# A change to a kernel

A Trainium2 kernel in raw Bass. Each change is traced through the code before it is run; then its result is given, and at the end why.

## The inputs

The reference program's inputs, by name, type and shape:

~~~text
x: float32 [4096, 512]
adj: float32 [4096, 4096]
L0_gnn_Wq: float32 [512, 512]
L0_gnn_bq: float32 [512]
L0_gnn_Wk: float32 [512, 512]
L0_gnn_bk: float32 [512]
L0_gnn_Wv: float32 [512, 512]
L0_gnn_bv: float32 [512]
L1_gnn_W1: float32 [512, 128]
L1_gnn_b1: float32 [128]
L1_gnn_W2: float32 [128, 512]
L1_gnn_b2: float32 [512]
~~~

## The kernel

This version passes the check below. Parts that the changes do not touch are left out, as marked.

~~~python
import math
from contextlib import ExitStack
import concourse.bass as bass
from concourse import mybir
F32 = mybir.dt.float32
F16 = mybir.dt.float16
BF16 = mybir.dt.bfloat16
U32 = mybir.dt.uint32
ALU = mybir.AluOpType
ACT = mybir.ActivationFunctionType
AX = mybir.AxisListType.X
ALL_MAX = bass.bass_isa.ReduceOp.max
P = 128
N, D, F = 4096, 512, 128
KD = D // P
NT = N // P
BANK = 512
XG = 4
IW = 256
IT = IW // P
NI = N // IW
NB = N // IW
NS = NI * NB
RING = 20
LAG = NB + 2
EXP_LAG = LAG - 1
STAGE = 3
ADJ_RING = 2
U_BANKS = 2 * IT
EPS = 1e-5
TOP = 2.0 ** 13
TINY = 2.0 ** -40
EXP_BITS = 0x7F800000
LOGIT = 0.5 / math.sqrt(D)
P_UP = 2.0 ** 12
X1_UP = 2.0 ** 10
Y_DOWN = 2.0 ** -18
X1_RING = 8
Y_FIRST = NS + 1
CW = 2 * IW
NC = N // CW
UNITS = NC * NB
UNIT = 2 * IT * IW
RAW_RING = 6
SLOTS = 33
Z_RING = 2
O_RING = 4
TW = CW // P
ORDER = [list(range(NC)), list(range(NC))[::-1]]
EARLY = 14
Y_LAST = (5, 9)
OUT_AT = 1
O_AT = (3, 6, 9, 12)
def unit_plan():
    units, loads, slot_of = [], [], {}
    free = [(0, slot) for slot in range(SLOTS)]
    for conv in range(2):
        for k, ic in enumerate(ORDER[conv]):
            for b in range(NB):
                n = len(units)
                load = None
                if conv == 0 or (ic, b) not in slot_of:
                    after, slot_of[ic, b] = free.pop(0)
                    load = len(loads)
                    loads.append((ic, b, slot_of[ic, b], after))
                units.append((conv, k, ic, b, load))
                if conv or n < UNITS - SLOTS:
                    free.append((n + 1, slot_of.pop((ic, b))))
    split_at = [[] for _ in units]
    for conv, first, end, start in ((0, EARLY, UNITS, 0), (1, UNITS, len(loads), 2)):
        for load in range(first, end):
            split_at[UNITS * conv + start + (load - first) * (UNITS - 1 - start) // (end - first)].append(load)
    own = {u[4]: n for n, u in enumerate(units)}
    for n, ls in enumerate(split_at):
        assert all(loads[l][3] <= n and own[l] >= n for l in ls)
    return units, loads, split_at
def gnn_program(nc, x, adj, wq, bq, wk, bk, wv, bv, w1, b1, w2, b2, out, x1_dram, g_dram, at_dram):
    with ExitStack() as ctx:
        def sb(name, shape, dt):
            return ctx.enter_context(nc.sbuf_tensor(name, shape, dt))
        def sem(name):
            return ctx.enter_context(nc.semaphore(name))
# ... lines 83 to 91 left out
        den = sb("den", [P, BANK], F32)
# ... lines 93 to 102 left out
        b1_c = sb("b1_c", [P, 1], F32)
# ... lines 104 to 106 left out
        mv = sb("mv", [P, IT, 2], F32)
        veps = sb("veps", [P, IT], F32)
        rstd = sb("rstd", [P, IT], F32)
        h_max = sb("h_max", [P, NC], F32)
        names = ["m0", "m1", "m2", "m3", "st_m", "st_wv", "st_w1", "st_gb", "mx_m", "mx_wv", "mx_w1", "mx_gb",
                 "e_m", "e_wv", "e_w1", "s_m", "s_wv", "s_w1", "mx_bv", "st_x", "mx_x", "e_x", "s_x", "k_g", "k_v",
                 "bound", "e_v", "s_v", "e_g", "s_g", "k_gs", "k_u", "k_l", "c0", "t0", "t1", "st_a", "mx_a",
                 "e_a", "s_a", "inv_h", "e_h", "s_h", "inv_z", "minus_half"]
        sc = sb("sc", [P, len(names)], F32)
        col = {name: sc[:, i:i + 1] for i, name in enumerate(names)}
        def cols(first, last):
            return sc[:, names.index(first):names.index(last) + 1]
        def flat(ap):
            return ap.rearrange("p a b -> p (a b)")
        def xt_block(part, k, tile, width=P):
            return xT[:, part, k * N + tile * P:k * N + tile * P + width]
        xt_tiles = [xT[:, part, :].rearrange("p (k n) -> p k n", k=KD) for part in range(2)]
# ... lines 124 to 137 left out
        hT = xt_f32[:, 0:N]
# ... lines 139 to 145 left out
        split = [flat(gT[:, :, :])[:, 2 * UNIT * i:2 * UNIT * (i + 1)] for i in range(2)]
# ... lines 147 to 151 left out
        split = [a.rearrange("p (two n) -> p two n", two=2) for a in split]
        assert len(split) == SLOTS
        h_hl = y_hl
        ht_place = [hT[:, D * i:D * (i + 1)] for i in range(8)]
        z_f, o_row, w2_s, b2_row = ht_place[0:2], ht_place[2:6], ht_place[6], ht_place[7]
        x1_res = [rest[:, D * i:D * (i + 1)] for i in range(O_RING)]
        bank = [ctx.enter_context(nc.psum_tensor(f"bank{i}", [P, BANK], F32)) for i in range(8)]
# ... lines 159 to 162 left out
        acc_bank = bank[4:6]
        ht_bank = bank[0:3]
        o_bank = [bank[6], bank[7], bank[3]]
        d_small, d_wq, d_wk, d_wv, d_w1, d_late, d_x1 = (
            sem(s) for s in ("d_small", "d_wq", "d_wk", "d_wv", "d_w1", "d_late", "d_x1"))
# ... lines 168 to 175 left out
        d_res = [sem(f"d_res{i}") for i in range(O_RING)]
        d_out = [sem(f"d_out{i}") for i in range(O_RING)]
        p_pre, p_xt, p_v, p_g, p_at, p_qk, p_mt, p_mr, p_pv, p_den, p_x1t, p_y, p_unit, p_ht, p_o = (
            sem("p_" + s) for s in "pre xt v g at qk mt mr pv den x1t y unit ht o".split())
        a_pre, a_xt, a_v, a_gf, a_g, a_at, a_exp, a_p, a_mr, a_w1, a_x1t, a_y, a_unit, a_h, a_ht, a_z = (
            sem("a_" + s) for s in "pre xt v gf g at exp p mr w1 x1t y unit h ht z".split())
        v_st, v_sc, v_sx, v_pre, v_xt, v_c, v_vf, v_v, v_g, v_add, v_run, v_fold, v_diag, v_sub, v_p, v_abs = (
            sem("v_" + s) for s in "st sc sx pre xt c vf v g add run fold diag sub p abs".split())
        v_r, v_var, v_x1, v_w1, v_x1t, v_y, v_sa, v_scales, v_unit, v_h, v_ht, v_or, v_ovar, v_o, v_chain = (
            sem("v_" + s) for s in "r var x1 w1 x1t y sa scales unit h ht or ovar o chain".split())
        g_id, g_ar, g_den, g_rstd, g_res, g_orstd = (sem("g_" + s) for s in "id ar den rstd res orstd".split())
        units, loads, split_at = unit_plan()
        block = ctx.enter_context(nc.Block())
        @block.sync
        def _(sp):
            sp.dma_start(bq_c[:, :], bq.rearrange("(p k) -> p k", k=KD)).then_inc(d_small, 16)
            sp.dma_start(bk_c[:, :], bk.rearrange("(p k) -> p k", k=KD)).then_inc(d_small, 16)
            sp.dma_start(b1_c[:, :], b1.rearrange("(p o) -> p o", o=1)).then_inc(d_small, 16)
            sp.dma_start(wq_raw, wq.rearrange("(p k) d -> p k d", k=KD)).then_inc(d_wq, 16)
            sp.dma_start(wk_raw, wk.rearrange("(p k) d -> p k d", k=KD)).then_inc(d_wk, 16)
            sp.dma_start(bv_row, bv.rearrange("(o d) -> o d", o=1).broadcast_to([P, D])).then_inc(d_small, 16)
            sp.dma_start(w1_stat, w1.rearrange("(p k) f -> p (k f)", k=KD)).then_inc(d_small, 16)
            sp.dma_start(wv_raw, wv.rearrange("(k p) d -> p k d", p=P)).then_inc(d_wv, 16)
# ... lines 199 to 201 left out
            def load_adj(q):
                i, b = divmod(2 * q, NB)
                sp.dma_start(adj_in[:, q % ADJ_RING, :, :],
                             adj[IW * i:IW * (i + 1), IW * b:IW * (b + 2)].rearrange("(t p) c -> p t c", p=P)
                             ).then_inc(d_adj[q % ADJ_RING], 16)
            def load_gt(i):
                sp.dma_start(gT[:, i % 2, :], g_dram[i]).then_inc(d_gt[i % 2], 16)
# ... lines 209 to 230 left out
            def load_raw(l):
                ic, b = loads[l][:2]
                if l >= RAW_RING:
                    sp.wait_ge(a_unit, l - RAW_RING + 1)
                    sp.wait_ge(v_unit, l - RAW_RING + 1)
                sp.dma_start(raw[l % RAW_RING].rearrange("p (i c) -> p i c", i=2),
                             at_dram.rearrange("(c i b) p n -> c b p i n", i=2, b=NB)[ic, b]
                             ).then_inc(d_raw[l % RAW_RING], 16)
            def load_x1(t):
                if t >= X1_RING:
                    sp.wait_ge(p_x1t, t - X1_RING + 1)
                sp.dma_start(x1_in[t % X1_RING], x1_dram[P * t:P * (t + 1), :]).then_inc(d_x1in[t % X1_RING], 16)
            x1_loads = 0
            for s in range(NS + LAG + 4):
# ... lines 245 to 273 left out
                if s > Y_FIRST:
                    for _ in range(2):
                        if x1_loads < NT - 2 and (x1_loads < NT - 4 or s >= NS + 7):
                            load_x1(x1_loads)
                            x1_loads += 1
            sp.wait_ge(v_x1, NI)
            sp.dma_start(x1_chunks[NI - 1], xr[:, :, :]).then_inc(d_x1, 16)
            for l in range(RAW_RING + EARLY, len(loads)):
                if l == UNITS + RAW_RING + NC:
                    sp.wait_ge(p_ht, NC)
                    sp.dma_start(w2_s, w2[:, :]).then_inc(d_late, 16)
                    sp.dma_start(b2_row, b2.rearrange("(o d) -> o d", o=1).broadcast_to([P, D])).then_inc(d_late, 16)
                load_raw(l)
        @block.tensor
        def _(pe):
            def product(dst, pairs):
                for i, (ah, al, bh, bl) in enumerate(pairs):
                    pe.matmul(dst, ah, bh, start=(i == 0), stop=False)
                    pe.matmul(dst, ah, bl, start=False, stop=False)
                    last = pe.matmul(dst, al, bh, start=False, stop=(i == len(pairs) - 1))
                return last
            def accumulate(dst, pairs):
                for i, (a, b) in enumerate(pairs):
                    last = pe.matmul(dst, a, b, start=(i == 0), stop=(i == len(pairs) - 1))
                return last
# ... lines 299 to 322 left out
            def x_transpose(t):
                pe.wait_ge(d_x[t // XG], 16)
                if t >= 2:
                    pe.wait_ge(a_xt, t - 1)
                    pe.wait_ge(v_xt, t - 1)
                for k in range(KD):
                    last = pe.transpose(xt_bank[t % 2][:, P * k:P * (k + 1)], xv[:, t, P * k:P * (k + 1)], ident[:, :])
                last.then_inc(p_xt, 1)
# ... lines 331 to 353 left out
            def adj_transpose(s):
                q = s // 2
                pe.wait_ge(d_adj[q % ADJ_RING], 16 * (q // ADJ_RING + 1))
                if s >= 1:
                    pe.wait_ge(a_at, s)
                for jj in range(IT):
                    for t in range(IT):
                        c = IW * (s % 2) + P * jj
                        last = pe.transpose(a_bank[:, IW * jj + P * t:IW * jj + P * (t + 1)],
                                            adj_in[:, q % ADJ_RING, t, c:c + P], ident[:, :])
                last.then_inc(p_at, 1)
            def logits(s):
                i, b = divmod(s, NB)
                if b == 0:
                    pe.wait_ge(d_gt[i % 2], 16 * (i // 2 + 1))
                if s >= 2:
                    pe.wait_ge(v_add, s - 1)
                g = gT[:, i % 2, :].rearrange("p (two k n) -> p two k n", two=2, k=KD)
                for jj in range(IT):
                    last = product(s_bank[s % 2][:, IW * jj:IW * (jj + 1)],
                                   [(xt_block(0, k, IT * b + jj), xt_block(1, k, IT * b + jj), g[:, 0, k, :], g[:, 1, k, :])
                                    for k in range(KD)])
                last.then_inc(p_qk, 1)
            def max_transpose(i):
                pe.wait_ge(v_fold, i + 1)
                if i >= 2:
                    pe.wait_ge(v_r, IT * (i - 1))
                for t in range(IT):
                    last = pe.transpose(misc[:, P * t:P * (t + 1)], fold[:, P * t:P * (t + 1)], ident[:, :])
                last.then_inc(p_mt, 1)
            def max_to_row(i):
                pe.wait_ge(v_diag, i + 1)
                pe.matmul(misc[:, 0:IW], ones[:, :], fold[:, :], start=True, stop=True).then_inc(p_mr, 1)
# ... lines 387 to 406 left out
            def denominators(i):
                pe.wait_ge(g_den, NB * (i + 1))
                pe.wait_ge(a_mr, min(i + 2, NI))
                for t in range(IT):
                    last = accumulate(misc[:, t:t + 1], [(den[:, IW * jj + P * t:IW * jj + P * (t + 1)], ones[:, 0:1])
                                                         for jj in range(IT)])
                last.then_inc(p_den, 1)
# ... lines 414 to 460 left out
                    denominators(j - 2)
            def h_transpose(g):
                pe.wait_ge(v_h, g + 1)
                if g >= 3:
                    pe.wait_ge(a_ht, g - 2)
                    pe.wait_ge(v_ht, g - 2)
                for i in range(TW):
                    last = pe.transpose(ht_bank[g % 3][:, P * i:P * (i + 1)],
                                        hT[:, CW * g + P * i:CW * g + P * (i + 1)], ident[:, :])
                last.then_inc(p_ht, 1)
            def o_rows(n):
                k, i = divmod(n, TW)
                if i == 0:
                    pe.wait_ge(a_z, k + 1)
                if n >= 3:
                    pe.wait_ge(v_or, n - 2)
                pe.matmul(o_bank[n % 3][:, :], z_f[k % Z_RING][:, P * i:P * (i + 1)], w2_s, start=True, stop=True).then_inc(p_o, 1)
            pe.wait_ge(a_y, NT // 2 - 1)
            pe.wait_ge(v_y, NT // 2 - 1)
            pe.wait_ge(v_r, NT - IT)
            unit_split = {(ic, b): split[slot] for ic, b, slot, _ in loads[:UNITS]}
            for conv, k, ic, b, load in units:
# ... lines 483 to 487 left out
                if n == 0:
# ... lines 489 to 493 left out
                    if b == NB - 1:
                        pe.wait_ge(a_y, NT // 2)
                        pe.wait_ge(v_y, NT // 2)
                if b == 0 and 2 <= n <= NC + 1:
                    pe.wait_ge(a_h, n - 1)
                if b == 0 and n > NC + 1:
                    pe.wait_ge(a_z, n - NC - 1)
                if conv == 1 and k == 0 and b == 0:
                    for g in range(3):
                        h_transpose(g)
                if conv == 1 and k == 0 and b % 2 == 0:
                    if b // 2 + 3 < NC:
                        h_transpose(b // 2 + 3)
                    pe.wait_ge(a_ht, b // 2 + 1)
                    pe.wait_ge(v_ht, b // 2 + 1)
                dst = acc_bank[n % 2][:, :].rearrange("p (i c) -> p i c", i=2)
                rhs = [unit_split[ic, b][:, part, :].rearrange("p (i j c) -> p i j c", i=2, j=IT) for part in range(2)]
                lhs = (y_hl, h_hl)[conv]
                for jj in range(IT):
# ... lines 513 to 515 left out
                    pe.matmul(dst, wh, rl, start=False, stop=False)
                    last = pe.matmul(dst, wl, rh, start=False, stop=(b == NB - 1 and jj == IT - 1))
                last.then_inc(p_unit, 1)
                if conv == 1 and k >= 1 and b in O_AT:
                    if k == 1 and b == O_AT[0]:
                        pe.wait_ge(d_late, 32)
                        pe.wait_ge(v_r, NT)
                    o_rows(TW * (k - 1) + O_AT.index(b))
            for n in range(NT - TW, NT):
                o_rows(n)
        @block.scalar
        def _(act):
# ... lines 528 to 534 left out
            def xt_hi(t):
                act.wait_ge(p_xt, t + 1)
                act.activation(xt_tiles[0][:, :, P * t:P * (t + 1)], xt_bank[t % 2][:, :].rearrange("p (k n) -> p k n", k=KD),
                               ACT.Identity, scale=col["s_x"]).then_inc(a_xt, 1)
# ... lines 539 to 566 left out
            def x1_hi(t):
                act.wait_ge(p_x1t, t + 1)
                if t >= 2:
                    act.wait_ge(p_y, t // 2)
                act.activation(x1T[t % 2][:, 0, :], bank[t % 2][:, :], ACT.Copy, scale=X1_UP).then_inc(a_x1t, 1)
            def y_hi(n):
                act.wait_ge(p_y, n + 1)
                act.activation(y_hl[:, 0, 2 * n:2 * n + 2, :], a_bank[:, 0:2 * F].rearrange("p (t f) -> p t f", f=F),
                               ACT.Copy, scale=Y_DOWN).then_inc(a_y, 1)
            def h_out(n):
                act.wait_ge(p_unit, NB * (n + 1))
                act.activation(hT[:, CW * n:CW * (n + 1)], acc_bank[n % 2][:, :], ACT.Relu, bias=b1_c[:, :],
                               scale=col["inv_h"]).then_inc(a_h, 1)
            def z_out(n):
                act.wait_ge(p_unit, NB * (NC + n + 1))
                if n >= Z_RING:
                    act.wait_ge(p_o, TW * (n - Z_RING + 1))
                act.activation(z_f[n % Z_RING], acc_bank[n % 2][:, :], ACT.Copy, scale=col["inv_z"]).then_inc(a_z, 1)
            def unit_hi(load):
                _, _, slot, after = loads[load]
                if load == 0:
                    act.wait_ge(v_sa, 1)
                act.wait_ge(d_raw[load % RAW_RING], 16 * (load // RAW_RING + 1))
                if 4 <= load < 4 + RING // 2:
                    last = NS - RING + 2 * (load - 4) + 2
# ... lines 592 to 601 left out
            for s in range(NS + LAG):
                if s < NS:
# ... lines 604 to 607 left out
                    elif s == 0:
                        act.wait_ge(v_g, NT // XG * KD)
                        act.wait_ge(v_c, NT)
                    act.activation(stage[:, s % STAGE, :], a_bank[:, :], ACT.Copy).then_inc(a_at, 1)
                e = s - EXP_LAG
                if 0 <= e < NS:
                    act.wait_ge(v_sub, e + 1)
                    p = ring[:, e % RING, :]
                    act.activation(p, p, ACT.Exp, scale=2.0).then_inc(a_exp, 1)
                    if e >= 2:
                        act.wait_ge(p_pv, e - 1)
                    act.wait_ge(a_exp, e + 1)
                    act.activation(pT[:, e % 2, 0, :], p, ACT.Copy, scale=P_UP).then_inc(a_p, 1)
                j, b = divmod(s, NB)
                if b == 0 and 1 <= j <= NI:
                    act.wait_ge(p_mr, j)
                    if j >= 2:
                        act.wait_ge(v_sub, NB * (j - 1))
                    act.activation(max_row[:, :], misc[:, 0:IW], ACT.Copy).then_inc(a_mr, 1)
                if s == NS:
                    act.wait_ge(d_w1, 16)
                    act.activation(w1_hl[:, 0, :, :].rearrange("p k f -> p (k f)"), w1_raw, ACT.Identity,
                                   scale=col["s_w1"]).then_inc(a_w1, 1)
                y = s - Y_FIRST
                if 0 < y < NT // 2:
                    y_hi(y - 1)
                if 0 <= y < NT // 2 - 1:
                    x1_hi(2 * y)
                    x1_hi(2 * y + 1)
                if s >= NS + LAG - EARLY:
                    unit_hi(s - (NS + LAG - EARLY))
            for n, (conv, k, ic, b, _) in enumerate(units):
# ... lines 640 to 645 left out
                    y_hi(NT // 2 - 1)
                if conv == 1 and k == 0 and b == 0:
                    h_out(NC - 1)
                    for g in range(NC):
                        act.wait_ge(p_ht, g + 1)
                        act.activation(h_hl[:, 0, TW * g:TW * (g + 1), :], ht_bank[g % 3][:, :].rearrange("p (t f) -> p t f", f=F),
                                       ACT.Copy).then_inc(a_ht, 1)
                elif b == OUT_AT and k >= 1:
                    (h_out, z_out)[conv](k - 1)
            z_out(NC - 1)
        @block.vector
        def _(dve):
            chained = [0]
            def link(ins):
                chained[0] += 1
                ins.then_inc(v_chain, 1)
                dve.wait_ge(v_chain, chained[0])
            def abs_max(dst, src):
                return dve.tensor_reduce(dst, src, AX, ALU.max, apply_absolute_value=True)
            def power(dst, src):
                link(dve.tensor_scalar(dst, src, TINY, None, ALU.max))
                link(dve.tensor_scalar(dst.bitcast(U32), dst.bitcast(U32), EXP_BITS, None, ALU.bitwise_and))
            def scale_of(dst, power_of):
                link(dve.reciprocal(dst, power_of))
                link(dve.tensor_scalar(dst, dst, TOP, None, ALU.mult))
            def minus_hi(dst, src, scale, hi):
                return dve.scalar_tensor_tensor(dst, src, scale, hi, ALU.mult, ALU.subtract)
            def group_max(i):
                dve.wait_ge(d_x[i], 16)
                link(abs_max(x_max[:, i:i + 1], flat(xv[:, XG * i:XG * (i + 1), :])))
# ... lines 676 to 726 left out
            def xt_lo(t):
                dve.wait_ge(a_xt, t + 1)
                minus_hi(xt_tiles[1][:, :, P * t:P * (t + 1)], xt_bank[t % 2][:, :].rearrange("p (k n) -> p k n", k=KD),
                         col["s_x"], xt_tiles[0][:, :, P * t:P * (t + 1)]).then_inc(v_xt, 1)
            def g_lo(n):
                dve.wait_ge(a_g, n + 1)
                hi, lo = (g_out[n // KD % 2][:, part, n % KD, :] for part in range(2))
                dve.tensor_tensor(lo, g_row[n % 2], hi, ALU.subtract).then_inc(v_g, 1)
# ... lines 735 to 740 left out
                dve.tensor_tensor_reduce(unused, xv[:, t, :], c_row, 1.0, 0.0, ALU.mult, ALU.add, col["t0"]).then_inc(v_c, 1)
                dve.wait_ge(v_c, t + 1)
                link(dve.tensor_scalar(c_all[:, t:t + 1], col["t0"], col["c0"], LOGIT, ALU.add, ALU.mult))
# ... lines 744 to 755 left out
            def halves(ap):
                return ap.rearrange("p (j i) -> p j i", j=IT)
            def subtract_max(e):
                if e % NB == 0:
                    dve.wait_ge(a_mr, e // NB + 1)
                    dve.wait_ge(v_run, e + NB)
                p = ring[:, e % RING, :]
                dve.tensor_tensor(halves(p), halves(p), max_row[:, :].unsqueeze(1).broadcast_to([P, IT, IW]),
                                  ALU.subtract).then_inc(v_sub, 1)
            def add_adj(s):
                dve.wait_ge(p_qk, s + 1)
                dve.wait_ge(a_at, s + 1)
                if s >= RING:
                    dve.wait_ge(a_p, s - RING + 1)
                    dve.wait_ge(v_p, s - RING + 1)
                    dve.wait_ge(g_den, s - RING + 1)
                elif s == 0:
                    for i in range(2):
                        dve.wait_ge(d_gout[i], 32 * (NT // XG // 2))
                dve.scalar_tensor_tensor(ring[:, s % RING, :], s_bank[s % 2][:, :], col["k_l"], stage[:, s % STAGE, :],
                                         ALU.mult, ALU.add).then_inc(v_add, 1)
            def running_max(s):
                dve.wait_ge(v_add, s + 1)
                b = s % NB
                if b >= 2:
                    dve.wait_ge(v_run, s)
                if b == 0:
                    return
                before = ring[:, (s - 1) % RING, :] if b == 1 else run_max[:, :]
                dve.tensor_tensor(run_max[:, :], before, ring[:, s % RING, :], ALU.max).then_inc(v_run, 1 + (b == 1))
            def fold_max(i):
                dve.wait_ge(v_run, NB * (i + 1))
                if i >= 1:
                    dve.wait_ge(p_mr, i)
                dve.tensor_tensor(fold[:, :], run_max[:, 0:IW], run_max[:, IW:2 * IW], ALU.max).then_inc(v_fold, 1)
            def max_diagonals(i):
                dve.wait_ge(p_mt, i + 1)
                link(dve.tensor_reduce(q_max[:, :], misc[:, 0:IW].rearrange("p (t n) -> p t n", t=IT), AX, ALU.max))
                c = c_all[:, IT * i:IT * (i + 1)]
                link(dve.tensor_tensor(q_max[:, :], q_max[:, :], c, ALU.add))
                link(dve.tensor_tensor(q_max[:, :], q_max[:, :], c, ALU.subtract))
                for t in range(IT):
                    last = dve.tensor_scalar(fold[:, P * t:P * (t + 1)], ident[:, :], q_max[:, t:t + 1], None, ALU.mult)
                    if t < IT - 1:
                        link(last)
                last.then_inc(v_diag, 1)
            def p_lo(e):
                dve.wait_ge(a_p, e + 1)
                minus_hi(pT[:, e % 2, 1, :], ring[:, e % RING, :], P_UP, pT[:, e % 2, 0, :]).then_inc(v_p, 1)
            def adj_maximum(s):
                i, b = divmod(s, NB)
                abs_max(adj_max[:, b:b + 1], stage[:, s % STAGE, :]).then_inc(v_abs, 1)
                if b == NB - 1:
                    dve.wait_ge(v_abs, s + 1)
                    link(dve.tensor_reduce(adj_all[:, i:i + 1], adj_max[:, :], AX, ALU.max))
# ... lines 811 to 825 left out
            def normalise(i):
                dve.wait_ge(g_rstd, i + 1)
                for t in range(IT):
                    ins = dve.tensor_scalar(xr[:, t, :], xr[:, t, :], mv[:, t, 0:1], rstd[:, t:t + 1], ALU.subtract, ALU.mult)
                ins.then_inc(v_x1, 1)
            def x1_lo(t):
                dve.wait_ge(a_x1t, t + 1)
                minus_hi(x1T[t % 2][:, 1, :], bank[t % 2][:, :], X1_UP, x1T[t % 2][:, 0, :]).then_inc(v_x1t, 1)
            def y_lo(n):
                dve.wait_ge(a_y, n + 1)
                minus_hi(y_hl[:, 1, 2 * n:2 * n + 2, :].rearrange("p t f -> p (t f)"), a_bank[:, 0:2 * F], Y_DOWN,
                         y_hl[:, 0, 2 * n:2 * n + 2, :].rearrange("p t f -> p (t f)")).then_inc(v_y, 1)
            def unit_lo(load):
                slot = loads[load][2]
                dve.wait_ge(a_unit, load + 1)
                minus_hi(split[slot][:, 1, :], raw[load % RAW_RING], col["s_a"], split[slot][:, 0, :]).then_inc(v_unit, 1)
            for s in range(NS + LAG + 4):
# ... lines 843 to 852 left out
                        fold_max(j)
                elif s == NS:
                    max_diagonals(j - 1)
                if 0 <= e < NS:
                    p_lo(e)
                if s < NS:
                    adj_maximum(s)
# ... lines 860 to 863 left out
                if s == NS:
                    dve.tensor_reduce(col["st_a"], adj_all[:, :], AX, ALU.max).then_inc(v_st, 1)
                    dve.wait_ge(a_w1, 1)
                    minus_hi(w1_hl[:, 1, :, :].rearrange("p k f -> p (k f)"), w1_raw, col["s_w1"],
                             w1_hl[:, 0, :, :].rearrange("p k f -> p (k f)")).then_inc(v_w1, 1)
                if s == NS + 4:
                    dve.wait_ge(g_ar, 3)
                    power(col["e_a"], col["mx_a"])
                    scale_of(col["s_a"], col["e_a"])
                    dve.tensor_scalar(col["inv_h"], col["e_a"], col["e_w1"], 1 / (TOP * TOP * X1_UP * Y_DOWN),
                                      ALU.mult, ALU.mult).then_inc(v_sa, 1)
                y = s - Y_FIRST
                if 0 < y < NT // 2:
                    y_lo(y - 1)
                if 0 <= y < NT // 2 - 1:
                    x1_lo(2 * y)
                    x1_lo(2 * y + 1)
                if NS + LAG - EARLY <= s < NS + LAG:
                    unit_lo(s - (NS + LAG - EARLY))
            def o_stats(n):
                o = o_row[n % O_RING]
                dve.wait_ge(p_o, n + 1)
                dve.wait_ge(g_res, n + 1)
                if n >= O_RING:
                    dve.wait_ge(d_out[n % O_RING], 16 * (n // O_RING))
                dve.tensor_tensor(o, o_bank[n % 3][:, :], x1_res[n % O_RING], ALU.add).then_inc(v_or, 1)
                dve.wait_ge(v_or, n + 1)
                link(dve.bn_stats(bn[:, :], o))
                link(dve.bn_aggr(mv[:, n % 2, :], bn[:, :]))
                dve.tensor_scalar(veps[:, n % 2:n % 2 + 1], mv[:, n % 2, 1:2], EPS, None, ALU.add).then_inc(v_ovar, 1)
            def o_normalise(n):
                dve.wait_ge(g_orstd, n + 1)
                o = o_row[n % O_RING]
                dve.tensor_scalar(o, o, mv[:, n % 2, 0:1], rstd[:, n % 2:n % 2 + 1], ALU.subtract, ALU.mult).then_inc(v_o, 1)
            def h_maximum(n):
                dve.wait_ge(a_h, n + 1)
                link(abs_max(h_max[:, n:n + 1], hT[:, CW * n:CW * (n + 1)]))
            for n, (conv, k, ic, b, _) in enumerate(units):
                for load in split_at[n]:
                    unit_lo(load)
# ... lines 904 to 909 left out
                    h_maximum(k - 1)
                if conv == 1 and k == 0 and b == 0:
                    h_maximum(NC - 1)
                    link(dve.tensor_reduce(col["t0"], h_max[:, :], AX, ALU.max))
                    power(col["e_h"], col["t0"])
                    scale_of(col["s_h"], col["e_h"])
                    link(dve.tensor_scalar(col["inv_z"], col["e_h"], col["e_a"], 1 / TOP ** 2, ALU.mult, ALU.mult))
                    for g in range(NC):
                        dve.tensor_scalar(hT[:, CW * g:CW * (g + 1)], hT[:, CW * g:CW * (g + 1)], col["s_h"], None,
                                          ALU.mult).then_inc(v_h, 1)
                    for g in range(NC):
                        dve.wait_ge(a_ht, g + 1)
                        minus_hi(h_hl[:, 1, TW * g:TW * (g + 1), :].rearrange("p t f -> p (t f)"), ht_bank[g % 3][:, :], 1.0,
                                 h_hl[:, 0, TW * g:TW * (g + 1), :].rearrange("p t f -> p (t f)")).then_inc(v_ht, 1)
                if conv == 1 and k >= 1:
                    if b - 1 in O_AT:
                        o_stats(TW * (k - 1) + O_AT.index(b - 1))
                    if b - 2 in O_AT:
                        o_normalise(TW * (k - 1) + O_AT.index(b - 2))
            for n in range(NT - TW, NT):
                o_stats(n)
                o_normalise(n)
        @block.gpsimd
        def _(pool):
            pool.memset(ident[:, :], 0.0).then_inc(g_id, 1)
            pool.memset(ones[:, :], 1.0)
            pool.memset(col["minus_half"], -0.5)
            pool.wait_ge(g_id, 1)
            pool.affine_select(out=ident[:, :], in_=ident[:, :], compare_op=ALU.not_equal, fill=1.0, base=0,
                               pattern=[[-1, P]], channel_multiplier=1).then_inc(g_id, 1)
            pool.wait_ge(v_st, 5)
            pool.partition_all_reduce(cols("mx_m", "mx_gb"), cols("st_m", "st_gb"), P, ALL_MAX).then_inc(g_ar, 1)
            pool.wait_ge(v_st, 6)
            pool.partition_all_reduce(col["mx_x"], col["st_x"], P, ALL_MAX).then_inc(g_ar, 1)
            for s in range(NS + LAG + 4):
                e = s - EXP_LAG
                if 0 <= e < NS:
                    i, b = divmod(e, NB)
                    pool.wait_ge(a_exp, e + 1)
                    if b == 0 and i >= 1:
                        pool.wait_ge(p_den, i)
                    if b == 0:
                        pool.tensor_copy(den[:, :], ring[:, e % RING, :]).then_inc(g_den, 1)
                    else:
                        pool.wait_ge(g_den, e)
                        pool.tensor_tensor(den[:, :], den[:, :], ring[:, e % RING, :], ALU.add).then_inc(g_den, 1)
                if s % NB == 1 + IT and s // NB >= 2:
                    i = s // NB - 2
                    pool.wait_ge(v_var, i + 1)
                    for t in range(IT):
                        last = pool.tensor_tensor(rstd[:, t:t + 1], veps[:, t:t + 1], col["minus_half"], ALU.pow)
                    last.then_inc(g_rstd, 1)
                if s == NS + 1:
                    pool.wait_ge(v_st, 7)
                    pool.partition_all_reduce(col["mx_a"], col["st_a"], P, ALL_MAX).then_inc(g_ar, 1)
            def tile_of(n):
                return TW * ORDER[1][n // TW] + n % TW
            def load_residual(n):
                t = tile_of(n)
                pool.dma_start(x1_res[n % O_RING], x1_dram[P * t:P * (t + 1), :]).then_inc(d_res[n % O_RING], 16)
            pool.wait_ge(d_x1, 16 * NI)
            pool.wait_ge(p_y, NT // 2)
            for n in range(O_RING):
                load_residual(n)
            pool.wait_ge(d_late, 32)
            for n in range(NT + 1):
                if n < NT:
                    pool.wait_ge(d_res[n % O_RING], 16 * (n // O_RING + 1))
                    pool.tensor_tensor(x1_res[n % O_RING], x1_res[n % O_RING], b2_row, ALU.add).then_inc(g_res, 1)
                    pool.wait_ge(v_ovar, n + 1)
                    pool.tensor_tensor(rstd[:, n % 2:n % 2 + 1], veps[:, n % 2:n % 2 + 1], col["minus_half"],
                                       ALU.pow).then_inc(g_orstd, 1)
                if n >= 1:
                    t = tile_of(n - 1)
                    pool.wait_ge(v_o, n)
                    pool.dma_start(out[P * t:P * (t + 1), :], o_row[(n - 1) % O_RING]).then_inc(d_out[(n - 1) % O_RING], 16)
                    if n - 1 + O_RING < NT:
                        load_residual(n - 1 + O_RING)
            for i in range(O_RING):
                pool.wait_ge(d_out[i], 16 * (NT // O_RING))
_INPUTS = ["x", "adj", "L0_gnn_Wq", "L0_gnn_bq", "L0_gnn_Wk", "L0_gnn_bk", "L0_gnn_Wv", "L0_gnn_bv",
           "L1_gnn_W1", "L1_gnn_b1", "L1_gnn_W2", "L1_gnn_b2"]
def kernel(**inputs):
    import numpy as np
    import concourse.bacc as bacc
    from concourse.bass_utils import run_bass_kernel_spmd
    nc = bacc.Bacc("TRN2", target_bir_lowering=False, num_devices=1)
    arrays = {f"in_{name}": np.ascontiguousarray(inputs[name]) for name in _INPUTS}
    args = [nc.dram_tensor(name, a.shape, mybir.dt.from_np(a.dtype), kind="ExternalInput").ap() for name, a in arrays.items()]
    out = nc.dram_tensor("out", (N, D), F32, kind="ExternalOutput").ap()
    x1_dram = nc.dram_tensor("x1_dram", (N, D), F32, kind="Internal").ap()
    g_dram = nc.dram_tensor("g_dram", (NI, P, 2 * KD * IW), F16, kind="Internal").ap()
    at_dram = nc.dram_tensor("at_dram", (NS, P, BANK), F32, kind="Internal").ap()
    gnn_program(nc, *args, out, x1_dram, g_dram, at_dram)
    return run_bass_kernel_spmd(nc, [arrays], core_ids=[0]).results[0]["out"]
~~~

## The check

Each version is built for the chip and then run in the instruction-level simulator with its race detector on. The run must end, and the outputs must be finite and agree with the reference within bounds. A version can fail by a data race, a semaphore race, a deadlock, NaN or inf, wrong values, a read of memory that it has not written, or a refusal by the build. The simulator fills memory that was never written with NaN and refuses most reads of bytes that still belong to an earlier tile.

## Change 1, to the kernel above

~~~diff
--- before.py
+++ after.py
@@ -44,6 +44,7 @@
 RAW_RING = 6
 SLOTS = 33
 Z_RING = 2
+H_BANKS = 3
 O_RING = 4
 TW = CW // P
 ORDER = [list(range(NC)), list(range(NC))[::-1]]
@@ -108,10 +109,12 @@
         veps = sb("veps", [P, IT], F32)
         rstd = sb("rstd", [P, IT], F32)
         h_max = sb("h_max", [P, NC], F32)
+        shift = sb("shift", [P, 2], F32)
+        minus_mean = sb("minus_mean", [P, 2], F32)
         names = ["m0", "m1", "m2", "m3", "st_m", "st_wv", "st_w1", "st_gb", "mx_m", "mx_wv", "mx_w1", "mx_gb",
                  "e_m", "e_wv", "e_w1", "s_m", "s_wv", "s_w1", "mx_bv", "st_x", "mx_x", "e_x", "s_x", "k_g", "k_v",
                  "bound", "e_v", "s_v", "e_g", "s_g", "k_gs", "k_u", "k_l", "c0", "t0", "t1", "st_a", "mx_a",
-                 "e_a", "s_a", "inv_h", "e_h", "s_h", "inv_z", "minus_half"]
+                 "e_a", "s_a", "inv_h", "e_h", "s_h", "inv_z", "minus_half", "minus_one"]
         sc = sb("sc", [P, len(names)], F32)
         col = {name: sc[:, i:i + 1] for i, name in enumerate(names)}
         def cols(first, last):
@@ -177,13 +180,13 @@
         d_out = [sem(f"d_out{i}") for i in range(O_RING)]
         p_pre, p_xt, p_v, p_g, p_at, p_qk, p_mt, p_mr, p_pv, p_den, p_x1t, p_y, p_unit, p_ht, p_o = (
             sem("p_" + s) for s in "pre xt v g at qk mt mr pv den x1t y unit ht o".split())
-        a_pre, a_xt, a_v, a_gf, a_g, a_at, a_exp, a_p, a_mr, a_w1, a_x1t, a_y, a_unit, a_h, a_ht, a_z = (
-            sem("a_" + s) for s in "pre xt v gf g at exp p mr w1 x1t y unit h ht z".split())
+        a_pre, a_xt, a_v, a_gf, a_g, a_at, a_exp, a_p, a_mr, a_w1, a_x1t, a_y, a_unit, a_h, a_ht, a_z, a_o = (
+            sem("a_" + s) for s in "pre xt v gf g at exp p mr w1 x1t y unit h ht z o".split())
         v_st, v_sc, v_sx, v_pre, v_xt, v_c, v_vf, v_v, v_g, v_add, v_run, v_fold, v_diag, v_sub, v_p, v_abs = (
             sem("v_" + s) for s in "st sc sx pre xt c vf v g add run fold diag sub p abs".split())
-        v_r, v_var, v_x1, v_w1, v_x1t, v_y, v_sa, v_scales, v_unit, v_h, v_ht, v_or, v_ovar, v_o, v_chain = (
-            sem("v_" + s) for s in "r var x1 w1 x1t y sa scales unit h ht or ovar o chain".split())
-        g_id, g_ar, g_den, g_rstd, g_res, g_orstd = (sem("g_" + s) for s in "id ar den rstd res orstd".split())
+        v_r, v_var, v_x1, v_w1, v_x1t, v_y, v_sa, v_scales, v_unit, v_hmax, v_h, v_ht, v_or, v_ovar, v_chain = (
+            sem("v_" + s) for s in "r var x1 w1 x1t y sa scales unit hmax h ht or ovar chain".split())
+        g_id, g_ar, g_den, g_rstd, g_res, g_norm, g_orstd = (sem("g_" + s) for s in "id ar den rstd res norm orstd".split())
         units, loads, split_at = unit_plan()
         block = ctx.enter_context(nc.Block())
         @block.sync
@@ -278,12 +281,35 @@
                             x1_loads += 1
             sp.wait_ge(v_x1, NI)
             sp.dma_start(x1_chunks[NI - 1], xr[:, :, :]).then_inc(d_x1, 16)
-            for l in range(RAW_RING + EARLY, len(loads)):
-                if l == UNITS + RAW_RING + NC:
-                    sp.wait_ge(p_ht, NC)
-                    sp.dma_start(w2_s, w2[:, :]).then_inc(d_late, 16)
-                    sp.dma_start(b2_row, b2.rearrange("(o d) -> o d", o=1).broadcast_to([P, D])).then_inc(d_late, 16)
-                load_raw(l)
+            def rows_of(n):
+                t = TW * ORDER[1][n // TW] + n % TW
+                return slice(P * t, P * (t + 1))
+            def load_residual(n):
+                sp.dma_start(x1_res[n % O_RING], x1_dram[rows_of(n), :]).then_inc(d_res[n % O_RING], 16)
+            def store_output(n):
+                sp.wait_ge(a_o, n + 1)
+                sp.dma_start(out[rows_of(n), :], o_row[n % O_RING]).then_inc(d_out[n % O_RING], 16)
+                if n + O_RING < NT:
+                    load_residual(n + O_RING)
+            for n, (conv, k, ic, b, _) in enumerate(units):
+                for load in split_at[n]:
+                    if load == UNITS + NC:
+                        sp.wait_ge(p_ht, NC)
+                        sp.dma_start(w2_s, w2[:, :]).then_inc(d_late, 16)
+                        sp.dma_start(b2_row, b2.rearrange("(o d) -> o d", o=1).broadcast_to([P, D])).then_inc(d_late, 16)
+                    if load + RAW_RING < len(loads):
+                        load_raw(load + RAW_RING)
+                if n == UNITS:
+                    sp.wait_ge(d_x1, 16 * NI)
+                    sp.wait_ge(p_y, NT // 2)
+                    for tile in range(O_RING):
+                        load_residual(tile)
+                if conv == 1 and k >= 1 and b - 3 in O_AT:
+                    store_output(TW * (k - 1) + O_AT.index(b - 3))
+            for n in range(NT - TW, NT):
+                store_output(n)
+            for i in range(O_RING):
+                sp.wait_ge(d_out[i], 16 * (NT // O_RING))
         @block.tensor
         def _(pe):
             def product(dst, pairs):
@@ -461,11 +487,11 @@
                     denominators(j - 2)
             def h_transpose(g):
                 pe.wait_ge(v_h, g + 1)
-                if g >= 3:
-                    pe.wait_ge(a_ht, g - 2)
-                    pe.wait_ge(v_ht, g - 2)
+                if g >= H_BANKS:
+                    pe.wait_ge(a_ht, g - H_BANKS + 1)
+                    pe.wait_ge(v_ht, g - H_BANKS + 1)
                 for i in range(TW):
-                    last = pe.transpose(ht_bank[g % 3][:, P * i:P * (i + 1)],
+                    last = pe.transpose(ht_bank[g % H_BANKS][:, P * i:P * (i + 1)],
                                         hT[:, CW * g + P * i:CW * g + P * (i + 1)], ident[:, :])
                 last.then_inc(p_ht, 1)
             def o_rows(n):
@@ -496,14 +522,13 @@
                         pe.wait_ge(v_y, NT // 2)
                 if b == 0 and 2 <= n <= NC + 1:
                     pe.wait_ge(a_h, n - 1)
+                    pe.wait_ge(v_hmax, n - 1)
                 if b == 0 and n > NC + 1:
                     pe.wait_ge(a_z, n - NC - 1)
                 if conv == 1 and k == 0 and b == 0:
-                    for g in range(3):
+                    for g in range(H_BANKS):
                         h_transpose(g)
                 if conv == 1 and k == 0 and b % 2 == 0:
-                    if b // 2 + 3 < NC:
-                        h_transpose(b // 2 + 3)
                     pe.wait_ge(a_ht, b // 2 + 1)
                     pe.wait_ge(v_ht, b // 2 + 1)
                 dst = acc_bank[n % 2][:, :].rearrange("p (i c) -> p i c", i=2)
@@ -516,6 +541,8 @@
                     pe.matmul(dst, wh, rl, start=False, stop=False)
                     last = pe.matmul(dst, wl, rh, start=False, stop=(b == NB - 1 and jj == IT - 1))
                 last.then_inc(p_unit, 1)
+                if conv == 1 and k == 0 and b % 2 == 0 and b // 2 + H_BANKS < NC:
+                    h_transpose(b // 2 + H_BANKS)
                 if conv == 1 and k >= 1 and b in O_AT:
                     if k == 1 and b == O_AT[0]:
                         pe.wait_ge(d_late, 32)
@@ -577,6 +604,14 @@
                 act.wait_ge(p_unit, NB * (n + 1))
                 act.activation(hT[:, CW * n:CW * (n + 1)], acc_bank[n % 2][:, :], ACT.Relu, bias=b1_c[:, :],
                                scale=col["inv_h"]).then_inc(a_h, 1)
+            def h_hi(g):
+                act.wait_ge(p_ht, g + 1)
+                act.activation(h_hl[:, 0, TW * g:TW * (g + 1), :], ht_bank[g % H_BANKS][:, :].rearrange("p (t f) -> p t f", f=F),
+                               ACT.Copy).then_inc(a_ht, 1)
+            def o_normalise(n):
+                act.wait_ge(g_orstd, n + 1)
+                o, i = o_row[n % O_RING], n % 2
+                act.activation(o, o, ACT.Identity, bias=shift[:, i:i + 1], scale=rstd[:, i:i + 1]).then_inc(a_o, 1)
             def z_out(n):
                 act.wait_ge(p_unit, NB * (NC + n + 1))
                 if n >= Z_RING:
@@ -609,6 +644,9 @@
                         act.wait_ge(v_g, NT // XG * KD)
                         act.wait_ge(v_c, NT)
                     act.activation(stage[:, s % STAGE, :], a_bank[:, :], ACT.Copy).then_inc(a_at, 1)
+                y = s - Y_FIRST
+                if 0 < y < NT // 2:
+                    y_hi(y - 1)
                 e = s - EXP_LAG
                 if 0 <= e < NS:
                     act.wait_ge(v_sub, e + 1)
@@ -628,9 +666,6 @@
                     act.wait_ge(d_w1, 16)
                     act.activation(w1_hl[:, 0, :, :].rearrange("p k f -> p (k f)"), w1_raw, ACT.Identity,
                                    scale=col["s_w1"]).then_inc(a_w1, 1)
-                y = s - Y_FIRST
-                if 0 < y < NT // 2:
-                    y_hi(y - 1)
                 if 0 <= y < NT // 2 - 1:
                     x1_hi(2 * y)
                     x1_hi(2 * y + 1)
@@ -646,13 +681,17 @@
                     y_hi(NT // 2 - 1)
                 if conv == 1 and k == 0 and b == 0:
                     h_out(NC - 1)
-                    for g in range(NC):
-                        act.wait_ge(p_ht, g + 1)
-                        act.activation(h_hl[:, 0, TW * g:TW * (g + 1), :], ht_bank[g % 3][:, :].rearrange("p (t f) -> p t f", f=F),
-                                       ACT.Copy).then_inc(a_ht, 1)
-                elif b == OUT_AT and k >= 1:
+                    for g in range(H_BANKS - 1):
+                        h_hi(g)
+                if conv == 1 and k == 0 and b % 2 == 0 and b // 2 + H_BANKS - 1 < NC:
+                    h_hi(b // 2 + H_BANKS - 1)
+                if b == OUT_AT and k >= 1:
                     (h_out, z_out)[conv](k - 1)
+                if conv == 1 and k >= 1 and b - 2 in O_AT:
+                    o_normalise(TW * (k - 1) + O_AT.index(b - 2))
             z_out(NC - 1)
+            for n in range(NT - TW, NT):
+                o_normalise(n)
         @block.vector
         def _(dve):
             chained = [0]
@@ -853,6 +892,14 @@
                         fold_max(j)
                 elif s == NS:
                     max_diagonals(j - 1)
+                y = s - Y_FIRST
+                if 0 < y < NT // 2:
+                    y_lo(y - 1)
+                if NS + LAG - EARLY < s <= NS + LAG:
+                    unit_lo(s - 1 - (NS + LAG - EARLY))
+                if 0 <= y < NT // 2 - 1:
+                    x1_lo(2 * y)
+                    x1_lo(2 * y + 1)
                 if 0 <= e < NS:
                     p_lo(e)
                 if s < NS:
@@ -872,14 +919,6 @@
                     scale_of(col["s_a"], col["e_a"])
                     dve.tensor_scalar(col["inv_h"], col["e_a"], col["e_w1"], 1 / (TOP * TOP * X1_UP * Y_DOWN),
                                       ALU.mult, ALU.mult).then_inc(v_sa, 1)
-                y = s - Y_FIRST
-                if 0 < y < NT // 2:
-                    y_lo(y - 1)
-                if 0 <= y < NT // 2 - 1:
-                    x1_lo(2 * y)
-                    x1_lo(2 * y + 1)
-                if NS + LAG - EARLY <= s < NS + LAG:
-                    unit_lo(s - (NS + LAG - EARLY))
             def o_stats(n):
                 o = o_row[n % O_RING]
                 dve.wait_ge(p_o, n + 1)
@@ -889,15 +928,21 @@
                 dve.tensor_tensor(o, o_bank[n % 3][:, :], x1_res[n % O_RING], ALU.add).then_inc(v_or, 1)
                 dve.wait_ge(v_or, n + 1)
                 link(dve.bn_stats(bn[:, :], o))
+                if n >= 2:
+                    dve.wait_ge(g_orstd, n - 1)
                 link(dve.bn_aggr(mv[:, n % 2, :], bn[:, :]))
                 dve.tensor_scalar(veps[:, n % 2:n % 2 + 1], mv[:, n % 2, 1:2], EPS, None, ALU.add).then_inc(v_ovar, 1)
-            def o_normalise(n):
-                dve.wait_ge(g_orstd, n + 1)
-                o = o_row[n % O_RING]
-                dve.tensor_scalar(o, o, mv[:, n % 2, 0:1], rstd[:, n % 2:n % 2 + 1], ALU.subtract, ALU.mult).then_inc(v_o, 1)
             def h_maximum(n):
-                dve.wait_ge(a_h, n + 1)
-                link(abs_max(h_max[:, n:n + 1], hT[:, CW * n:CW * (n + 1)]))
+                dve.wait_ge(p_unit, NB * (n + 1))
+                dve.tensor_reduce(h_max[:, n:n + 1], acc_bank[n % 2][:, :], AX, ALU.max).then_inc(v_hmax, 1)
+            def h_scaled(g):
+                dve.wait_ge(a_h, g + 1)
+                h = hT[:, CW * g:CW * (g + 1)]
+                dve.tensor_scalar(h, h, col["s_h"], None, ALU.mult).then_inc(v_h, 1)
+            def h_lo(g):
+                dve.wait_ge(a_ht, g + 1)
+                minus_hi(h_hl[:, 1, TW * g:TW * (g + 1), :].rearrange("p t f -> p (t f)"), ht_bank[g % H_BANKS][:, :], 1.0,
+                         h_hl[:, 0, TW * g:TW * (g + 1), :].rearrange("p t f -> p (t f)")).then_inc(v_ht, 1)
             for n, (conv, k, ic, b, _) in enumerate(units):
                 for load in split_at[n]:
                     unit_lo(load)
@@ -910,30 +955,31 @@
                     h_maximum(k - 1)
                 if conv == 1 and k == 0 and b == 0:
                     h_maximum(NC - 1)
+                    dve.wait_ge(v_hmax, NC)
                     link(dve.tensor_reduce(col["t0"], h_max[:, :], AX, ALU.max))
+                    link(dve.tensor_scalar(col["t0"], col["t0"], col["inv_h"], b1_c[:, :], ALU.mult, ALU.add))
                     power(col["e_h"], col["t0"])
                     scale_of(col["s_h"], col["e_h"])
+                    for g in range(H_BANKS):
+                        h_scaled(g)
+                    for g in range(H_BANKS - 1):
+                        h_lo(g)
                     link(dve.tensor_scalar(col["inv_z"], col["e_h"], col["e_a"], 1 / TOP ** 2, ALU.mult, ALU.mult))
-                    for g in range(NC):
-                        dve.tensor_scalar(hT[:, CW * g:CW * (g + 1)], hT[:, CW * g:CW * (g + 1)], col["s_h"], None,
-                                          ALU.mult).then_inc(v_h, 1)
-                    for g in range(NC):
-                        dve.wait_ge(a_ht, g + 1)
-                        minus_hi(h_hl[:, 1, TW * g:TW * (g + 1), :].rearrange("p t f -> p (t f)"), ht_bank[g % 3][:, :], 1.0,
-                                 h_hl[:, 0, TW * g:TW * (g + 1), :].rearrange("p t f -> p (t f)")).then_inc(v_ht, 1)
-                if conv == 1 and k >= 1:
-                    if b - 1 in O_AT:
-                        o_stats(TW * (k - 1) + O_AT.index(b - 1))
-                    if b - 2 in O_AT:
-                        o_normalise(TW * (k - 1) + O_AT.index(b - 2))
+                if conv == 1 and k == 0 and b % 2 == 0:
+                    if b // 2 + H_BANKS < NC:
+                        h_scaled(b // 2 + H_BANKS)
+                    if b // 2 + H_BANKS - 1 < NC:
+                        h_lo(b // 2 + H_BANKS - 1)
+                if conv == 1 and k >= 1 and b - 1 in O_AT:
+                    o_stats(TW * (k - 1) + O_AT.index(b - 1))
             for n in range(NT - TW, NT):
                 o_stats(n)
-                o_normalise(n)
         @block.gpsimd
         def _(pool):
             pool.memset(ident[:, :], 0.0).then_inc(g_id, 1)
             pool.memset(ones[:, :], 1.0)
             pool.memset(col["minus_half"], -0.5)
+            pool.memset(col["minus_one"], -1.0)
             pool.wait_ge(g_id, 1)
             pool.affine_select(out=ident[:, :], in_=ident[:, :], compare_op=ALU.not_equal, fill=1.0, base=0,
                                pattern=[[-1, P]], channel_multiplier=1).then_inc(g_id, 1)
@@ -962,31 +1008,23 @@
                 if s == NS + 1:
                     pool.wait_ge(v_st, 7)
                     pool.partition_all_reduce(col["mx_a"], col["st_a"], P, ALL_MAX).then_inc(g_ar, 1)
-            def tile_of(n):
-                return TW * ORDER[1][n // TW] + n % TW
-            def load_residual(n):
-                t = tile_of(n)
-                pool.dma_start(x1_res[n % O_RING], x1_dram[P * t:P * (t + 1), :]).then_inc(d_res[n % O_RING], 16)
-            pool.wait_ge(d_x1, 16 * NI)
-            pool.wait_ge(p_y, NT // 2)
-            for n in range(O_RING):
-                load_residual(n)
+            def residual(n):
+                pool.wait_ge(d_res[n % O_RING], 16 * (n // O_RING + 1))
+                pool.tensor_tensor(x1_res[n % O_RING], x1_res[n % O_RING], b2_row, ALU.add).then_inc(g_res, 1)
             pool.wait_ge(d_late, 32)
-            for n in range(NT + 1):
-                if n < NT:
-                    pool.wait_ge(d_res[n % O_RING], 16 * (n // O_RING + 1))
-                    pool.tensor_tensor(x1_res[n % O_RING], x1_res[n % O_RING], b2_row, ALU.add).then_inc(g_res, 1)
-                    pool.wait_ge(v_ovar, n + 1)
-                    pool.tensor_tensor(rstd[:, n % 2:n % 2 + 1], veps[:, n % 2:n % 2 + 1], col["minus_half"],
-                                       ALU.pow).then_inc(g_orstd, 1)
-                if n >= 1:
-                    t = tile_of(n - 1)
-                    pool.wait_ge(v_o, n)
-                    pool.dma_start(out[P * t:P * (t + 1), :], o_row[(n - 1) % O_RING]).then_inc(d_out[(n - 1) % O_RING], 16)
-                    if n - 1 + O_RING < NT:
-                        load_residual(n - 1 + O_RING)
-            for i in range(O_RING):
-                pool.wait_ge(d_out[i], 16 * (NT // O_RING))
+            for n in range(2):
+                residual(n)
+            for n in range(NT):
+                if n + 2 < NT:
+                    residual(n + 2)
+                i = n % 2
+                pool.wait_ge(v_ovar, n + 1)
+                if n >= 2:
+                    pool.wait_ge(a_o, n - 1)
+                pool.tensor_tensor(minus_mean[:, i:i + 1], mv[:, i, 0:1], col["minus_one"], ALU.mult).then_inc(g_norm, 1)
+                pool.tensor_tensor(rstd[:, i:i + 1], veps[:, i:i + 1], col["minus_half"], ALU.pow).then_inc(g_norm, 1)
+                pool.wait_ge(g_norm, 2 * (n + 1))
+                pool.tensor_tensor(shift[:, i:i + 1], minus_mean[:, i:i + 1], rstd[:, i:i + 1], ALU.mult).then_inc(g_orstd, 1)
 _INPUTS = ["x", "adj", "L0_gnn_Wq", "L0_gnn_bq", "L0_gnn_Wk", "L0_gnn_bk", "L0_gnn_Wv", "L0_gnn_bv",
            "L1_gnn_W1", "L1_gnn_b1", "L1_gnn_W2", "L1_gnn_b2"]
 def kernel(**inputs):
~~~

### Trace

1. The hunks in diff order.
 - Constants: `H_BANKS = 3`.
 - SBUF: `shift`, `minus_mean` [P,2] and the column `minus_one`.
 - Semaphores: `a_o`, `v_hmax`, `g_norm` added; `v_o` dropped.
 - SP: raw loads follow `split_at`. Residual loads, output stores and the final `d_out` waits move here from Pool.
 - PE: `h_transpose(b//2+3)` moves behind the unit's matmuls; a `v_hmax` wait guards `acc_bank`.
 - ACT: `h_hi` is spread over b; `o_normalise` is new; `y_hi` goes ahead of the Exp.
 - DVE: `y_lo`, `unit_lo` (one step later) and `x1_lo` go ahead of `p_lo`. `h_maximum` reads `acc_bank` in PSUM. `h_scaled`/`h_lo` are spread. `inv_z` comes later.
 - Pool: `minus_one` memset, `residual`, `minus_mean`, `rstd`, `shift`.

2. Constants: NC=8, NB=16, UNITS=128, NT=32, TW=4. Conv 1 reuses 33 retained blocks, so len(loads)=128+95=223. Conv 0 places loads 14..127; conv 1 places load L at 130+(L-128)*125//95.

3. SP raw loads. `load_raw(load + RAW_RING)` for loads 14..216 gives 20..222, each once, the same set as the old range. Load 136 sits at n=140. There SP waits `p_ht` 8, which PE reaches after unit 136. Does any engine up to unit 136 need raw 142? Its split is at n=148, so no. `load_raw(L+6)` waits for `a_unit` and `v_unit` L+1, produced in the same unit n by ACT and DVE, whose raw L was issued six loads earlier. No cycle follows.

4. w2 and b2 land in `ht_place[6]` and `[7]`, hT groups 6 and 7. `p_ht` 8 covers PE's last read, and `v_h` 7 and 8 precede those transposes. The old SBUF read by `h_maximum` is gone. This holds.

5. Residuals. SP waits `d_x1` 256 and `p_y` 16 at n=128, the same two conditions Pool had. `load_residual(n+4)` follows `a_o` n+1, which follows `g_orstd`, `v_ovar` and `v_or`, so DVE has read the slot. One DMA per `d_res` semaphore is outstanding.

6. Stores. For n=0 PE works at k=1 b=3, DVE at b=4, ACT at b=5, SP at b=6. The last in-loop tile is 27 (k=7, SP b=15); 28..31 run in the tails. `o_stats(4)` waits `d_out[0]` 16, from store 0 issued at k=1 b=6. Final waits are 16*8=128 per slot, with eight stores each.

7. Pool. At n=2, `residual(4)` waits for a load issued after `a_o` 1, which needs `g_orstd` 1 from iteration 0. In general `residual(n+2)` needs store n-2 issued, which needs `g_orstd` n-1 from two iterations back. At n=30 and 31 it is skipped. `minus_mean` and `rstd` raise `g_norm` to 2(n+1) before `shift` reads them. Reuse of `rstd` and `shift` waits for `a_o` n-1, the reader of tile n-2. Reuse of `mv` and `veps` by DVE waits for `g_orstd` n-1, covering iteration n-2. All operands are SBUF, legal for Pool. `minus_one` is written before the affine_select that raises `g_id`, long before its first read.

8. ACT normalisation: `Identity(rstd*o + shift)` with shift = -mean*rstd equals (o-mean)*rstd. Bias and scale are [P,1] SBUF pointers, a form ScalarE takes.

9. Transposes. At b=0 PE issues 0, 1, 2, waits `a_ht` and `v_ht` 1, runs the unit, then transposes 3 (needs `v_h` 4, `a_ht` 1, `v_ht` 1). DVE at b=0 scales 0..2, does lo 0 and 1, then scales 3 and does lo 2. ACT does hi 0, 1, 2. At b=2: scale 4, hi 3, lo 3, transpose 4. At b=8: scale 7, transpose 7, hi 6. At b=10: hi 7, lo 7. PE at b=14 needs counts of 8, already raised. At n=130, load 128 has after=129, which is unit 128 finishing; that needs only b=0 work. No deadlock.

10. Bank reuse in `ht_bank`: transpose g waits for both readers of g-3, and `h_lo` waits for `a_ht`, so ACT and DVE never meet on one bank there. h_hl overwrites y_hl only after `p_ht` 1, which PE raises after its conv 0 matmuls, and matmuls complete in order.

11. `inv_z` is now computed after `h_lo(1)`. Who orders it before `z_out(0)`? That waits `p_unit` 144; PE's b=14 wait on `v_ht` 8 includes `h_lo(2)`, issued after the linked `inv_z`. This closes.

12. Maximum algebra: relu is monotone and `inv_h` is positive, so max(acc)*inv_h+b1 bounds h; a negative result is lifted by TINY in `power`. `h_max` is waited on by `v_hmax` 8. Both pointer scalars are fp32.

13. Early phase. `y_hi(y-1)` at step s needs `p_y` y. `unit_hi(13)` is at s=273 and `unit_lo(13)` at s=274, inside the DVE loop. `unit_lo(0)` at 261 follows `v_sa` at 260. `p_lo(255)` is at s=272, ahead of anything load 13 could need. The PE order of x1_transpose, y_rows and attend, and SP lines 245 to 273, are left out, so the shift against SP's early raw loads is not fully checkable.

14. `h_maximum` against `h_out`. DVE: `dve.wait_ge(p_unit, NB * (n + 1))`, then a reduce of `acc_bank[n % 2][:, :]`. ACT: `act.wait_ge(p_unit, NB * (n + 1))`, then an activation from the same `acc_bank[n % 2][:, :]`. Is there an order between them? The old maximum waited on `a_h` and read hT in SBUF; that wait is gone. ACT waits on nothing from `v_hmax`. PE waits on both, before overwriting the bank.

15. For n=7 both engines sit at conv 1, k=0, b=0, and both are released by `p_unit` 128. They then stream 512 columns of bank 5 on all 128 partitions together. For n=0, bank 4 has the same shape with `p_unit` 16. The Trainium skill's PSUM page says two engines on one bank and quadrant collide, ScalarE read with VectorE read included, with an error raised and wrong data read. Each other ACT/DVE pair on one bank in the printed code is ordered (for instance `xt_lo` by `a_xt`, `x1_lo` by `a_x1t`, `y_lo` by `a_y`, `h_lo` by `a_ht`).

16. Weighing. Counts, slots, aliases and algebra close. The one unclosed access is the DVE read of `acc_bank` beside ACT's read, a bank conflict first met at group 0. As both are reads, a detector looking only for conflicting bytes would let it through; that is the main doubt. The forecast is that the unordered bank access is reported.

Verdict before the run: it fails with a data race (chance of passing: 44 in 100).

### Result

The version failed with a data race.

~~~text
PsumBankConflict: PSUM bank conflict (core 0): Activation READ(bank4) and the earlier DVE READ(bank4) both use PSUM bank 4, partitions 0-31, and nothing orders them: the earlier instruction is DVE instruction #1964 and engine Activation is only synchronized with DVE instructions through #1957.
Prior Instruction I-25837 : DVE TensorReduce wait:S[p_unit]>=16 out=[dt.float32@h_max_set:[[8, 128], [1, 1]]] in=[dt.float32@bank4_set:[[512, 128], [1, 512]]] op=AluOpType.max axis=AxisListType.X  update:S[v_hmax]++1
Current Instruction I-20452 : ACT Activation wait:S[p_unit]>=16 out=[dt.float32@xT_set:[[16384, 128], [1, 512]]] in=[dt.float32@bank4_set:[[512, 128], [1, 512]], dt.float32@b1_c_set:[[1, 128], [1, 1]], dt.float32@sc_set+40:[[46, 128], [1, 1]], 0] func=ActivationFunctionType.Relu  update:S[a_h]++1
~~~

## Trying a fix

Steps 14 and 15 already found this fault: DVE TensorReduce #1964 and the Activation Relu, both released by `p_unit>=16`, read bank4 unordered. The repair must order them; `h_maximum` waiting on `a_h` does so and still reads PSUM, as the change intended.

~~~diff
--- before.py
+++ after.py
@@ -934,5 +934,5 @@
                 dve.tensor_scalar(veps[:, n % 2:n % 2 + 1], mv[:, n % 2, 1:2], EPS, None, ALU.add).then_inc(v_ovar, 1)
             def h_maximum(n):
-                dve.wait_ge(p_unit, NB * (n + 1))
+                dve.wait_ge(a_h, n + 1)
                 dve.tensor_reduce(h_max[:, n:n + 1], acc_bank[n % 2][:, :], AX, ALU.max).then_inc(v_hmax, 1)
             def h_scaled(g):
~~~

`a_h` n+1 comes from `h_out(n)`, itself behind `p_unit`, so the matmuls, ACT's read and DVE's read follow one another. PE's waits on `a_h` and `v_hmax` guard the bank's next write. ACT waits on no `v_hmax`, so no cycle arises at conv 1, b=0; the earlier kernel had the same wait. The remaining risk is a second fault in the moved residual, store or transpose work, which the first message may have hidden. Chance of passing: 86 in 100.

The patched version passed the check.

The run confirms that the order now given to the two reads removes the report, and the check finds no second fault behind it; the patched version was not run on a chip. The patch cures the fault, and `h_maximum` still reads PSUM. It gives up a DVE reduce that starts without ACT: for group 7 at conv 1, b=0, it follows `h_out(7)`.

## Why change 1 failed

The deciding rule stands on the Trainium skill's PSUM page and in the message: two engines may not access one bank and quadrant at once, reads against reads included. In the kernel before the change, `h_maximum` waited for `a_h` and read `hT` in SBUF, so no second reader touched the bank.

On a chip the run would go wrong when the reads overlap: the page measured `PSUM_COLLISION`, status 1004 and mostly wrong data.

The trace in hindsight. Steps 14 and 15 decided it, and both hold. Step 15's group 0 case is the pair in the message. Step 16's doubt, "a detector looking only for conflicting bytes would let it through", is settled: this checker reports two reads. Recounted: 223 loads, load 136 at n=140, load 142 at n=148, `p_ht` 8 after unit 136, `z_out(0)` at 144, tile 27 last in the loop. Step 13 left SP's early raw loads open on left-out lines; the patched version keeps that order and passed, so the simulator found no fault there.

To carry over. When a reduction is moved from an SBUF copy to its PSUM source, list every access, read or write, that another engine makes to that bank in the same quadrants, and check that waits, direct or through a third engine, order each of them against the new read. A shared producer count and a later wait by the overwriting engine do not order them.
